# A change to a kernel

A Trainium2 kernel in raw Bass. Each change is traced through the code before it is run; then its result is given, and at the end why.

## The inputs

From the reference program:

~~~python
kernel_name = 'mk_perceiver_d2_seqx_r4_b472a0'
~~~

The reference program's inputs, by name, type and shape:

~~~text
x: float32 [1, 128, 256]
ctx_512: float32 [1, 12544, 128]
L0_xattn_Wq: float32 [256, 256]
L0_xattn_bq: float32 [256]
L0_xattn_Wk: float32 [128, 256]
L0_xattn_bk: float32 [256]
L0_xattn_Wv: float32 [128, 256]
L0_xattn_bv: float32 [256]
L0_xattn_Wo: float32 [256, 256]
L0_xattn_bo: float32 [256]
L0_attn_Wq: float32 [256, 1024]
L0_attn_Wk: float32 [256, 1024]
L0_attn_Wv: float32 [256, 1024]
L0_attn_Wo: float32 [1024, 256]
L0_attn_bo: float32 [256]
L0_ffn_ln_gamma: float32 [256]
L0_ffn_ln_beta: float32 [256]
L0_ffn_gate_w: float32 [8, 256]
L0_ffn_w1: float32 [8, 512, 256]
L0_ffn_w2: float32 [8, 256, 512]
L1_xattn_Wq: float32 [256, 256]
L1_xattn_Wkv: float32 [512, 128]
L1_xattn_Wo: float32 [256, 256]
L1_attn_Wq: float32 [256, 256]
L1_attn_Wk: float32 [256, 256]
L1_attn_Wv: float32 [256, 256]
L1_attn_Wu: float32 [256, 256]
L1_attn_Wo: float32 [256, 256]
L1_ffn_Wg: float32 [16, 256]
L1_ffn_We_gate: float32 [16, 128, 256]
L1_ffn_We_up: float32 [16, 128, 256]
L1_ffn_We_down: float32 [16, 256, 128]
L1_ffn_Ws_gate: float32 [512, 256]
L1_ffn_Ws_up: float32 [512, 256]
L1_ffn_Ws_down: float32 [256, 512]
L1_ffn_Wsg: float32 [1, 256]
~~~

## The kernel

This version passes the check below. Parts that the changes do not touch are left out, as marked.

~~~python
from contextlib import ExitStack
import concourse.bass as bass
import numpy as np
from concourse import mybir
F32 = mybir.dt.float32
BF16 = mybir.dt.bfloat16
ALU = mybir.AluOpType
ACT = mybir.ActivationFunctionType
AX = mybir.AxisListType
P = 128
D = 256
DC = D // P
CD = 128
KEYS = 12544
HEADS = 16
HD = D // HEADS
VW = HD + 1
TILES = KEYS // P
CHUNK = 1792
CHUNKS = KEYS // CHUNK
CT = CHUNK // P
UNIT = 448
UNITS = KEYS // UNIT
UPC = CHUNK // UNIT
GT = 7
GROUPS = TILES // GT
FIRST = CHUNKS + 1
GPC = CT // GT
GH = 8
BATCHES = 4
REST_SLOTS = 2
PREP = (("K", 0, 1), ("K", 1, 3), ("K", 2, 5), ("K", 3, 7), ("V", 0, 9), ("V", 1, 10), ("V", 2, 11), ("V", 3, 13))
FIRST_PREP = (("K", 0), ("K", 1), ("V", 0), ("K", 2), ("V", 1), ("K", 3), ("V", 2), ("V", 3))
V_TILES = ((0, 3), (3, 6), (6, 10), (10, 14))
V_BEFORE_MAX = 3
HALF_READ = 3
K_AT = {j: n for kind, n, j in PREP if kind == "K"}
V_AT = {j: n for kind, n, j in PREP if kind == "V"}
MAX_AHEAD = 6
EARLY = -(-MAX_AHEAD // UPC)
STACK = 6 * HD
QPART = (0, 0, 0, 1, 1, 2)
KROWS = ((0, 3), (48, 2), (80, 1))
SROWS = STACK + 3
LH, LD = 16, 64
LEPS = 1e-3
E0, F0 = 8, 512
E1, F1 = 16, 128
FS = 512
SLOTS1 = E1 + FS // F1
EPP = SLOTS1 // (GH // 2)
LN_EPS = 1e-5
_CONSTS = {"ident": P, "causal": P, "numsel": 2 * P - HD, "densel": 2 * P - HD, "blockdiag": P,
           "rev0": E0, "rev1": E1, "onecol": 31, "spread": LH * LD}
def _const_at(name):
    at = 0
    for n, w in _CONSTS.items():
        if n == name:
            return at, at + w
        at += w
# ... lines 61 to 63 left out
    def put(name, a):
        lo, hi = _const_at(name)
        out[:, lo:hi] = a
# ... lines 67 to 78 left out
def program(nc, a, out):
    ctx = ExitStack()
    with ctx:
        def sb(name, shape, dt=F32):
            return ctx.enter_context(nc.sbuf_tensor(name, shape, dt))
        sems = {}
        def sem(name):
            if name not in sems:
                sems[name] = ctx.enter_context(nc.semaphore(name))
            return sems[name]
        k_scratch = nc.dram_tensor("k_scratch", [2, HEADS, 3, HD, KEYS], BF16, kind="Internal").ap()
        v_scratch = nc.dram_tensor("v_scratch", [2 * HEADS, P, TILES * VW], F32, kind="Internal").ap()
        q_scratch = nc.dram_tensor("q_scratch", [2, 3, D, P], BF16, kind="Internal").ap()
        consts = sb("consts", [P, sum(_CONSTS.values())])
        def const(name):
            lo, hi = _const_at(name)
            return consts[:, lo:hi]
        ident, causal, blockdiag = const("ident"), const("causal"), const("blockdiag")
        numsel, densel, onecol, spread = const("numsel"), const("densel"), const("onecol"), const("spread")
# ... lines 98 to 103 left out
        wo = sb("wo", [P, 2, DC, D])
# ... lines 105 to 107 left out
        xs = sb("xs", [P, 7, D])
        xb = sb("xb", [P, 2, D])
# ... lines 110 to 113 left out
        attnT = sb("attnT", [P, DC, P])
        rden = sb("rden", [P, DC, P])
# ... lines 116 to 133 left out
        w2 = region_w[:, 0:32 * D].rearrange("p (f c) -> p f c", f=32)
# ... lines 135 to 137 left out
        o_heads = sb("o_heads", [P, HEADS, P])
        PARTS = CHUNK * 3 // 2
        VRING = GH * CT * VW
# ... lines 141 to 160 left out
        q2T = linq[:, 0:2, :]
        kvu = o_heads[:, 0:6, :].rearrange("p a b -> p (a b)")
        kvm = linq[:, 2:4, :]
        o2 = linq[:, 4:6, :].rearrange("p a b -> p (a b)")
        o2sq = linq[:, 6:8, :].rearrange("p a b -> p (a b)")
        o2T = link[:, 0:2, :]
        h1T = vbuf[:, :, :].rearrange("p a b -> p (a b)")[:, 0:20 * P].rearrange("p (e n) -> p e n", e=20)
        acc = link[:, 0:8, :].rearrange("p a b -> p (a b)").rearrange("p (s c) -> p s c", s=4)
        silu_g = probs[:, :, 0:4 * P]
        psum = ctx.enter_context(nc.psum_tensor("psum", [P, 8, 512], F32))
        bank = [psum[:, b, :] for b in range(8)]
        s_slots = [psum[:, 0:2, :].rearrange("p a b -> p (a b)"), psum[:, 2:4, :].rearrange("p a b -> p (a b)")]
        o_bank = bank[4]
        x_bank = bank[5]
        a_banks = [bank[6], bank[7]]
        block = ctx.enter_context(nc.Block())
        KREST_AHEAD, VBATCH_AHEAD = 2, BATCHES
        REDUCED_AHEAD = 2
        SPLIT_AHEAD = REST_SLOTS
        STORED_K, STORED_V = 16 * GH, 16
        def prep_use(p, c):
            return FIRST // 2 + CHUNKS * p + c - FIRST
        def halves(eng, layer, pair):
            for half in range(2):
                p = (2 * layer + half + 1) % 4
                some = lambda c: c if p else None
                first = half * (GH // 2)
                with eng.Fori(first, first + GH // 2 - 1) as i:
                    c = 2 * (i - first) + p % 2
                    pair(i, False, p, (some(c), some(c + 1)))
                pair(first + GH // 2 - 1, half == 1, p, (None if p % 2 else some(CHUNKS - 1), None))
        def batch_tiles(m):
            return range(*V_TILES[m])
        def once(eng, name, *pairs):
            for dst, src in pairs:
                eng.dma_start(dst, src).then_inc(sem(name), 16)
            return 16 * len(pairs)
        on_all = lambda v: v.rearrange("(a n) -> a n", a=1).broadcast_to([P, v.shape[0]])
        def vcols(buf, t):
            return vbuf[:, buf, t * VW:t * VW + 32]
        def stack(eng, layer, h, buf, cols, name):
            for row, parts in KROWS:
                rows = parts * HD
                eng.dma_start(kstack[row:row + rows, buf, cols],
                              k_scratch[layer, bass.ds(h, 1)].rearrange("a s d k -> (a s d) k")[0:rows, cols])\
                    .then_inc(sem(name), 16)
        @block.sync
        def _(sp):
# ... lines 209 to 211 left out
            def load_ctx(c, buf, half):
                at = half * (CHUNK // 2)
                sp.dma_start(ctx_buf[buf][:, at:at + CHUNK // 2],
                             a["ctxT"][:, bass.ds(c * CHUNK + at, CHUNK // 2)])\
                    .then_inc(sem(f"ctx_loaded{buf}_{half}"), 16)
            def store_k(p, c, g, buf):
                sp.wait_ge(sem("k_unit_split"), SPLIT_AHEAD + UPC * (g + 1))
                for h in range(GH):
                    sp.dma_start(k_scratch[p // 2, GH * (p % 2) + h, :, :, bass.ds(c * CHUNK, CHUNK)]
                                 .rearrange("s d k -> d s k"), k_parts[buf][h * HD:(h + 1) * HD])\
                        .then_inc(sem(f"k_stored{buf}"), 16)
            def store_v(p, c, g, buf):
                sp.wait_ge(sem("v_batch_done"), VBATCH_AHEAD + BATCHES * (g + 1))
                sp.dma_start(v_scratch[GH * p:GH * (p + 1), :, bass.ds(c * CT * VW, CT * VW)]
                             .rearrange("h p n -> p h n"),
                             v_ring[buf].rearrange("p h t c -> p h (t c)")).then_inc(sem(f"v_stored{buf}"), 16)
# ... lines 228 to 235 left out
            def stack_q(layer):
                sp.wait_ge(sem("q_split"), layer + 1)
                for g in range(DC):
                    sp.dma_start(q_scratch[layer, :, g * P:(g + 1) * P, :].rearrange("s r n -> r s n"), qp[:, g])\
                        .then_inc(sem("q_stored"), 16)
                sp.wait_ge(sem("q_stored"), 16 * DC * (layer + 1))
                for b, s in enumerate(QPART):
                    sp.dma_start(qstack[b * HD:(b + 1) * HD, :, :],
                                 q_scratch[layer, s].rearrange("(h d) n -> d h n", d=HD))\
                        .then_inc(sem("q_stacked"), 16)
            def after_chunk(p, c, g, buf, ahead=None):
                if ahead is not None:
                    sp.wait_ge(sem("v_in_psum"), BATCHES * (g + 1))
                    for half in range(2):
                        load_ctx(c + ahead, buf, half)
                store_k(p, c, g, buf)
                store_v(p, c, g, buf)
# ... lines 253 to 259 left out
            def load_k(layer, h, buf, c):
                stack(sp, layer, h, buf, slice(c * CHUNK, (c + 1) * CHUNK), f"k_loaded{buf}_{c}")
            def load_v(layer, h, buf):
                sp.dma_start(vbuf[:, buf, 0:TILES * VW],
                             v_scratch[bass.ds(layer * HEADS + h, 1)].rearrange("a p n -> p (a n)"))\
                    .then_inc(sem(f"v_loaded{buf}"), 16)
            def load_ones(buf):
                sp.dma_start(kstack[STACK:SROWS, buf, :], a["ones"]).then_inc(sem(f"ones_loaded{buf}"), 16)
            def second_stack_start(layer):
                for c in range(EARLY):
                    load_k(layer, 1, 1, c)
            after_chunk(0, CHUNKS - 1, CHUNKS - 1, 0, 2)
            sp.wait_ge(sem("v_in_psum"), BATCHES * FIRST)
            second_stack_start(0)
            for buf, uses in ((0, FIRST // 2), (1, FIRST // 2 - 1)):
# ... lines 275 to 279 left out
            def attention_loads(layer):
# ... lines 281 to 286 left out
                else:
                    store_v(3, 0, 3 * CHUNKS, 0)
                    store_k(3, 0, 3 * CHUNKS, 0)
                    sp.wait_ge(sem("k_in_psum"), UPC * (3 * CHUNKS + 1))
                    sp.wait_ge(sem("v_in_psum"), BATCHES * (3 * CHUNKS + 1))
                    for half in range(2):
                        load_ctx(1, 0, half)
# ... lines 294 to 304 left out
                def head(h, par, more, p, c, new_piece, extra=None):
                    g = CHUNKS * (p or 0) + c if p else None
                    for cc in range(CHUNKS):
                        if more:
                            sp.wait_ge(sem("scores_done"), (base + h) * GROUPS + GPC * (cc + 1))
                            if new_piece:
                                sp.wait_ge(sem("k_stored0"), STORED_K * (prep_use(new_piece, cc) + 2))
# ... lines 312 to 314 left out
                        if p and cc == 5 and not (isinstance(c, int) and c == CHUNKS - 1):
                            sp.wait_ge(sem("v_in_psum"), BATCHES * g + HALF_READ)
                            load_ctx(c + 1, 0, 0)
                        if extra and cc == 5:
                            extra()
                    if p:
                        if not (isinstance(c, int) and c == CHUNKS - 1):
                            sp.wait_ge(sem("v_in_psum"), BATCHES * (g + 1))
                            load_ctx(c + 1, 0, 1)
                        store_v(p, c, g, 0)
                    if more:
                        sp.wait_ge(sem("head_done"), base + h + 1)
                        if new_piece:
                            sp.wait_ge(sem("v_stored0"), STORED_V * (prep_use(new_piece, CHUNKS) + 1))
                        load_v(layer, h + 2, par)
                for half in range(2):
# ... lines 331 to 334 left out
                        def lin_in():
                            cols = bass.ds(n * (3072 // 4), 3072 // 4)
                            once(sp, "lin_weights_loaded",
                                 (lin_w[:, :, cols], a["lin_w"].rearrange("(k p) n -> p k n", p=P)[:, :, cols]))
                        def lin_out():
                            once(sp, "lin_weights_loaded",
                                 (lin_wo[:, bass.ds(2 * n, 2), :],
                                  a["lin_wo"].rearrange("(f p) c -> p f c", p=P)[:, bass.ds(2 * n, 2), :]))
                        def experts_in():
                            cols = bass.ds(n * EPP * P, EPP * P)
                            for s in range(2):
                                once(sp, "experts_loaded",
                                     (we_in[:, :, s, cols], a["we_in"][:, s, cols].rearrange("(k p) f -> p k f", p=P)))
                        def experts_out():
                            once(sp, "experts_loaded",
                                 (we_out[:, bass.ds(n * EPP, EPP), :],
                                  a["we_out"].rearrange("(e p) c -> p e c", p=P)[:, bass.ds(n * EPP, EPP), :]))
# ... lines 352 to 364 left out
                    head(2 * i, 0, half == 0, None if p % 2 else p, CHUNKS - 1, new_piece, beside[0])
                    if layer == 0 and half == 1:
                        sp.wait_ge(sem("k_stored0"), STORED_K * (prep_use(2, CHUNKS) + 1))
                        sp.wait_ge(sem("v_stored0"), STORED_V * (prep_use(2, CHUNKS) + 1))
                        once(sp, "w1_loaded", (w1[:, :, :], a["w1"].rearrange("(k p) n -> p k n", p=P)))
                    head(2 * i + 1, 1, half == 0, None, 0, new_piece, beside[1])
                    if layer == 1 and half == 0:
                        for part in range(2):
                            sp.wait_ge(sem(f"ctx_loaded0_{part}"), 16 * (prep_use(3, CHUNKS) + 1))
                        once(sp, "lin2_weights_loaded",
                             (w_q2, a["w_q2"].rearrange("(k p) n -> p k n", p=P)),
                             (w_o2, a["w_o2"].rearrange("(k p) n -> p k n", p=P)))
            attention_loads(0)
            sp.wait_ge(sem("head_done"), HEADS)
            load_ones(0)
            for c in range(CHUNKS):
                load_k(1, 0, 0, c)
            second_stack_start(1)
            w2_rows = a["w2"].rearrange("(f p) c -> p f c", p=P)
            sp.wait_ge(sem("lin_v_in_psum"), 2)
            once(sp, "w2_loaded", (w2[:, 0:24, :], w2_rows[:, 0:24, :]))
            sp.wait_ge(sem("block_out"), 2)
            once(sp, "w2_loaded", (w2[:, 24:32, :], w2_rows[:, 24:32, :]))
            for h in range(2):
                load_v(1, h, h)
            sp.wait_ge(sem("h0_in_psum"), E0)
            for half in range(2):
                load_ctx(0, 0, half)
            sp.wait_ge(sem("expert_in_psum"), E0)
            load_ones(1)
            stack_q(1)
            attention_loads(1)
            sp.wait_ge(sem("out_ready"), 1)
            sp.dma_start(out, xs[:, 6, :]).then_inc(sem("out_stored"), 16)
            sp.wait_ge(sem("out_stored"), 16)
        @block.tensor
        def _(pe):
            mm, tr = pe.matmul, pe.transpose
            def transpose_xhat(k, src, slot, b):
                for c in range(DC):
                    ins = tr(bank[b][:, c * P:(c + 1) * P], src[:, c * P:(c + 1) * P], ident)
                ins.then_inc(sem("xhatT_in_psum"), 1)
            def project_q(layer, par, b):
                for g in range(DC):
                    for c in range(DC):
                        ins = mm(bank[b][:, g * P:(g + 1) * P], wq[:, layer, c, g * P:(g + 1) * P],
                                 xhatT[:, par, c, :], start=(c == 0), stop=(c == DC - 1))
                ins.then_inc(sem("q_in_psum"), 1)
            pe.wait_ge(sem("kv_weights_loaded"), 64)
            def k_unit(p, buf, n, b):
                mm(b[:, 0:UNIT], wk[:, p * P:(p + 1) * P], ctx_buf[buf][:, n * UNIT:(n + 1) * UNIT],
                   start=True, stop=True).then_inc(sem("k_in_psum"), 1)
            def v_batch(p, buf, m, b):
                for k, t in enumerate(batch_tiles(m)):
                    ins = mm(b[:, k * P:(k + 1) * P], ctx_buf[buf][:, t * P:(t + 1) * P], wv[:, p * P:(p + 1) * P],
                             start=True, stop=True)
                ins.then_inc(sem("v_in_psum"), 1)
            def max_matmul(n, a_, qh, keys):
                pe.wait_ge(sem("unit_reduced"), REDUCED_AHEAD + n - 1)
                mm(a_banks[a_ % 2][:, 0:UNIT], qstack[0:STACK, bass.ds(qh, 1), :], keys, start=True, stop=True)\
                    .then_inc(sem("unit_in_psum"), 1)
            def first_stack_units(c, par, uses):
                pe.wait_ge(sem("q_stacked"), 96)
                pe.wait_ge(sem(f"first_stack_loaded{par}"), 48 * (uses + 1))
                for n in range(UPC):
                    max_matmul(UPC * c + n, n, 0, kstack[0:STACK, 0, bass.ds(c * CHUNK + n * UNIT, UNIT)])
            def first_prep(c, use, buf, stack=True, p=0):
                for kind, n in FIRST_PREP:
                    if kind == "K":
                        if n % 2 == 0:
                            pe.wait_ge(sem(f"ctx_loaded{buf}_{n // 2}"), 16 * (use + 1))
                        pe.wait_ge(sem("k_rest_done"), UPC * c + n + 1)
                        k_unit(p, buf, n, bank[n % 2])
                    else:
                        if stack and n == BATCHES - 1:
                            first_stack_units(c - 2, buf, use - 1)
                        pe.wait_ge(sem("v_batch_done"), BATCHES * c + n + 1)
                        v_batch(p, buf, n, bank[2 + n])
            first_prep(0, 0, 0, stack=False)
# ... lines 444 to 456 left out
            def chunk_before_layer1():
                g = 3 * CHUNKS
                for half in range(2):
                    pe.wait_ge(sem(f"ctx_loaded0_{half}"), 16 * (prep_use(3, 0) + 1))
                for m in range(BATCHES):
                    v_batch(3, 0, m, bank[4 + m])
                for n in range(UPC):
                    pe.wait_ge(sem("k_rest_done"), UPC * g + n + 1)
                    k_unit(3, 0, n, bank[2 + n % 2])
            def attention(layer):
                base = layer * HEADS
                def max_unit(h, par, a_, loads=None):
                    n = (base + h) * UNITS + a_
                    if a_ % UPC == 0:
                        pe.wait_ge(sem(f"k_loaded{par}_{a_ // UPC}"),
                                   48 * (layer * (HEADS // 2) + loads + (1 if par else 0)))
                    max_matmul(n, a_, h, kstack[0:STACK, par, a_ * UNIT:(a_ + 1) * UNIT])
                def max_row(h, par):
                    pe.wait_ge(sem("negmax_split"), base + h + 1)
                    tr(x_bank[96:99, 0:P // 2].bitcast(BF16), negparts[:, par, :], identb[:, :])\
                        .then_inc(sem("negmax_in_psum"), 1)
                def prep_beside(p, c, j):
                    g = CHUNKS * p + c
                    for at, (kind, n, beside) in enumerate(PREP):
                        if beside != j:
                            continue
                        if kind == "K" and n % 2 == 0:
                            pe.wait_ge(sem(f"ctx_loaded0_{n // 2}"), 16 * (prep_use(p, c) + 1))
                        if at == 0:
                            pe.wait_ge(sem("v_batch_done"), VBATCH_AHEAD + BATCHES * g)
                        elif PREP[at - 1][0] == "K":
                            pe.wait_ge(sem("k_rest_done"), KREST_AHEAD + UPC * g + PREP[at - 1][1] + 1)
                        else:
                            pe.wait_ge(sem("v_batch_done"), VBATCH_AHEAD + BATCHES * g + PREP[at - 1][1] + 1)
                        if kind == "K":
                            k_unit(p, 0, n, x_bank)
                        else:
                            v_batch(p, 0, n, x_bank)
                def scores(h, par, j):
                    if j == 0:
                        pe.wait_ge(sem("qstack_max_ready"), base + h + 1)
                        pe.wait_ge(sem(f"ones_loaded{par}"), 16 * (layer + 1))
                    for t in range(GT):
                        key = (j * GT + t) * P
                        ins = mm(s_slots[j % 2][:, t * P:(t + 1) * P], kstack[0:SROWS, par, key:key + P],
                                 qstack[0:SROWS, bass.ds(h, 1), :], start=True, stop=True)
                    ins.then_inc(sem("scores_done"), 1)
                def values(h, par, j, loads):
                    pe.wait_ge(sem("exp_done"), (base + h) * GROUPS + j + 1)
                    if j == 0:
                        pe.wait_ge(sem("o_copied"), base + h + 1)
                        pe.wait_ge(sem(f"v_loaded{par}"), 16 * (layer * (HEADS // 2) + loads + 1))
                        pe.wait_ge(sem("vbuf_padded"), layer + 1)
                    for t in range(GT):
                        tile, g = j * GT + t, (j * GT + t) % 4
                        ins = mm(o_bank[32 * g:32 * g + 32, 0:P], vcols(par, tile),
                                 probs[:, j % 2, t * P:(t + 1) * P], start=(tile < 4), stop=(tile >= TILES - 4))
                    if j == GROUPS - 1:
                        ins.then_inc(sem("head_done"), 1)
                pe.wait_ge(sem("k_rest_done"), KREST_AHEAD + UPC * (CHUNKS * (2 * layer + 1) + 1))
                pe.wait_ge(sem("v_batch_done"), VBATCH_AHEAD + BATCHES * (CHUNKS * (2 * layer + 1) + 1))
                pe.wait_ge(sem("q_stacked"), 96 * (layer + 1))
                if layer == 1:
# ... lines 520 to 525 left out
                def pair(i, last, p, chunks):
                    for par in range(2):
                        h = 2 * i + par
                        end = last and par == 1
                        for j in range(GROUPS):
                            if j == GROUPS - 2 and not end:
                                if chunks[par] is not None:
                                    pe.wait_ge(sem("v_batch_done"),
                                               VBATCH_AHEAD + BATCHES * (CHUNKS * p + chunks[par]) + V_BEFORE_MAX)
                                max_row(h + 1, 1 - par)
                            if j < GROUPS - 1:
                                scores(h, par, j + 1)
                            elif not end:
                                scores(h + 1, 1 - par, 0)
                            def unit(a_):
                                if a_ < UNITS and not end:
                                    max_unit(h + 1, 1 - par, a_, i + par)
                                elif a_ >= UNITS and not last:
                                    max_unit(h + 2, par, a_ - UNITS, i + 1)
                            unit(2 * j + MAX_AHEAD)
                            if chunks[par] is not None:
                                prep_beside(p, chunks[par], j)
                            unit(2 * j + 1 + MAX_AHEAD)
                            values(h, par, j, i)
                halves(pe, layer, pair)
                for g in range(DC):
                    for hh in range(8):
                        h = 8 * g + hh
                        pe.wait_ge(sem("o_copied"), 1 + base + h + 1)
                        lo = P - HD - HD * hh
                        mm(bank[g][:, 0:P], numsel[:, lo:lo + P], o_heads[:, h, :], start=(hh == 0), stop=(hh == 7))
                    for hh in range(8):
                        lo = P - HD - HD * hh
                        ins = mm(bank[2 + g][:, 0:P], densel[:, lo:lo + P], o_heads[:, 8 * g + hh, :],
                                 start=(hh == 0), stop=(hh == 7))
                    ins.then_inc(sem("o_gathered"), 1)
                pe.wait_ge(sem("attnT_ready"), layer + 1)
                pe.wait_ge(sem("mid_weights_loaded"), 16 * 11)
                for g in range(DC):
                    ins = mm(bank[6][:, 0:D], attnT[:, g, :], wo[:, layer, g, :], start=(g == 0), stop=(g == DC - 1))
                ins.then_inc(sem("block_out"), 1)
            def normed(k, b):
                pe.wait_ge(sem("xhat_ready"), k + 1 if k < 3 else k)
                transpose_xhat(k, xhat, 0, b)
            pe.wait_ge(sem("identb_ready"), 1)
            attention(0)
            normed(1, 0)
            pe.wait_ge(sem("lin_weights_loaded"), 32 * (GH // 2))
            pe.wait_ge(sem("xhatT_ready"), 2)
            for m in range(2):
                for f in range(8):
                    for c in range(DC):
                        ins = mm(bank[1 + 2 * m + f // 4][:, (f % 4) * P:(f % 4 + 1) * P],
                                 lin_w[:, c, 1024 * m + f * P:1024 * m + (f + 1) * P], xhatT[:, 1, c, :],
                                 start=(c == 0), stop=(c == DC - 1))
# ... lines 581 to 618 left out
            def expert_in0(e):
                b = 1 + e % 2
                if e >= 2:
                    pe.wait_ge(sem("h0_ready"), e - 1)
                for f in range(4):
                    for c in range(DC):
                        at = e * F0 + f * P
                        ins = mm(bank[b][:, f * P:(f + 1) * P], w1[:, c, at:at + P], xhatT[:, 0, c, :],
                                 start=(c == 0), stop=(c == DC - 1))
                ins.then_inc(sem("h0_in_psum"), 1)
            def gate_logits(w, n, b, par):
                for c in range(DC):
                    ins = mm(bank[b][:, 0:n], xhatT[:, par, c, :], w[:, c, :], start=(c == 0), stop=(c == DC - 1))
                ins.then_inc(sem("logits_in_psum"), 1)
            expert_in0(0)
            expert_in0(1)
            pe.wait_ge(sem("rn_ready"), 1)
            transpose_xhat(3, rn, 0, 3)
            pe.wait_ge(sem("xhatT_ready"), 4)
            gate_logits(gate0, E0, 0, 1)
            pe.wait_ge(sem("w2_loaded"), 32)
            for e in range(E0):
                if e >= 1 and e + 1 < E0:
                    expert_in0(e + 1)
                b = 4 + e % 4
                if e >= 4:
                    pe.wait_ge(sem("expert_mixed"), e - 3)
                pe.wait_ge(sem("h0_ready"), e + 1)
                for f in range(4):
                    ins = mm(bank[b][:, 0:D], h0T[:, 4 * e + f, :], w2[:, 4 * e + f, :], start=(f == 0), stop=(f == 3))
                ins.then_inc(sem("expert_in_psum"), 1)
            normed(4, 0)
            pe.wait_ge(sem("xhatT_ready"), 5)
            project_q(1, 0, 1)
            pe.wait_ge(sem("expert_mixed"), E0)
            chunk_before_layer1()
            attention(1)
            normed(5, 0)
# ... lines 657 to 690 left out
            def experts_in(r):
                if r >= 2:
                    pe.wait_ge(sem("h1_ready"), r - 1)
                for s in range(2):
                    for f in range(4):
                        for c in range(DC):
                            at = (4 * r + f) * P
                            ins = mm(bank[1 + 2 * (r % 2) + s][:, f * P:(f + 1) * P], we_in[:, c, s, at:at + P],
                                     xhatT[:, 0, c, :], start=(c == 0), stop=(c == DC - 1))
                    ins.then_inc(sem("gate_in_psum" if s == 0 else "up_in_psum"), 1)
            def experts_out(r):
                pe.wait_ge(sem("h1_ready"), r + 1)
# ... lines 703 to 722 left out
        def _(act):
            def std(k):
                act.wait_ge(sem("var_ready"), k + 1)
                act.activation(small[:, 10:11], small[:, 8:9], ACT.Sqrt).then_inc(sem("std_ready"), 1)
# ... lines 727 to 731 left out
            def first_part(p, g, use, buf, n, b):
                if n == 0:
                    act.wait_ge(sem(f"k_stored{buf}"), STORED_K * (use + 1))
                act.wait_ge(sem("k_in_psum"), UPC * g + n + 1)
                act.activation(k_parts[buf][:, 0, n * UNIT:(n + 1) * UNIT], b[:, 0:UNIT],
                               ACT.Identity, bias=bk[:, p:p + 1]).then_inc(sem("k1_done"), 1)
            def second_part(g, buf, n):
                act.wait_ge(sem("k_rest_done"), KREST_AHEAD + UPC * g + n + 1)
                act.activation(k_parts[buf][:, 1, n * UNIT:(n + 1) * UNIT], k_rest[:, n % REST_SLOTS, :], ACT.Copy)\
                    .then_inc(sem("k2_done"), 1)
            def two_parts(p, g, use, buf, banks):
                for n in range(UPC):
                    first_part(p, g, use, buf, n, banks[n % 2])
                    if n:
                        second_part(g, buf, n - 1)
                second_part(g, buf, UPC - 1)
            def first_stack(c, par, uses):
                act.wait_ge(sem(f"k_stored{par}"), STORED_K * (uses + 1))
                stack(act, 0, 0, 0, bass.ds(c * CHUNK, CHUNK), f"first_stack_loaded{par}")
            def first_prep(c, use, buf, p=0):
                two_parts(p, c, use, buf, bank[0:2])
                first_stack(c - 1, 1 - buf, use + buf)
# ... lines 754 to 760 left out
            def attention(layer):
                base = layer * HEADS
                def exp_group(h, j):
                    act.wait_ge(sem("scores_done"), (base + h) * GROUPS + j + 1)
                    act.activation(probs[:, j % 2, :], s_slots[j % 2][:, 0:GT * P], ACT.Exp)\
                        .then_inc(sem("exp_done"), 1)
                def put_max(h, par):
                    act.wait_ge(sem("negmax_in_psum"), base + h + 1)
                    act.activation(qstack[96:99, bass.ds(h, 1), :],
                                   x_bank[96:99, 0:P // 2].bitcast(BF16), ACT.Copy)\
                        .then_inc(sem("qstack_max_ready"), 1)
                def copy_out(h, par):
                    act.wait_ge(sem("head_done"), base + h + 1)
                    if layer == 0:
                        act.wait_ge(sem("v_stored1"), STORED_V * (FIRST // 2 + 1))
                    ins = act.activation(o_heads[:, bass.ds(h, 1), :], o_bank[:, 0:P], ACT.Copy)
                    ins.then_inc(sem("o_copied"), 1)
                if layer == 0:
                    act.sem_inc(sem("o_copied"), 1)
                if layer == 1:
                    two_parts(3, 3 * CHUNKS, prep_use(3, 0), 0, bank[2:4])
                act.wait_ge(sem("q_stacked"), 96 * (layer + 1))
                put_max(0, 0)
                def pair(i, last, p, chunks):
                    for par in range(2):
                        h = 2 * i + par
                        for j in range(1, GROUPS):
                            exp_group(h, j)
                            if j - 1 in K_AT and chunks[par] is not None:
                                c = chunks[par]
                                first_part(p, CHUNKS * p + c, prep_use(p, c), 0, K_AT[j - 1], x_bank)
                            if j == GROUPS - 2 and not (last and par == 1):
                                put_max(h + 1, 1 - par)
                        if not (last and par == 1):
                            exp_group(h + 1, 0)
                        copy_out(h, par)
                exp_group(0, 0)
                halves(act, layer, pair)
# ... lines 799 to 834 left out
        def _(pool):
            def cast(dst, src):
                return pool.tensor_tensor(dst, src, unity[:, :].broadcast_to(list(src.shape)), ALU.mult)
            pool.memset(unity[:, :], 1.0).then_inc(sem("unity_ready"), 1)
            pool.wait_ge(sem("unity_ready"), 1)
            def split_unit(g, buf, n, both=True):
                cols = slice(n * UNIT, (n + 1) * UNIT)
                rest = k_rest[:, n % REST_SLOTS, :]
                if both:
                    pool.wait_ge(sem("k_rest_done"), KREST_AHEAD + UPC * g + n + 1)
                    cast(k_parts[buf][:, 1, cols], rest).then_inc(sem("k2_done"), 1)
                pool.wait_ge(sem("k2_done"), UPC * g + n + 1)
                pool.tensor_tensor(k_parts[buf][:, 2, cols], rest, k_parts[buf][:, 1, cols], ALU.subtract)\
                    .then_inc(sem("k_unit_split"), 1)
# ... lines 849 to 853 left out
            def split_max(h, par, layer):
                n = layer * HEADS + h
                pool.wait_ge(sem("negmax_ready"), n + 1)
                cast(negparts[:, par, 0:1], negmax[:, par]).then_inc(sem("split_step"), 1)
                pool.wait_ge(sem("split_step"), 3 * n + 1)
                pool.tensor_tensor(negrest[:, par], negmax[:, par], negparts[:, par, 0:1], ALU.subtract)\
                    .then_inc(sem("split_step"), 1)
                pool.wait_ge(sem("split_step"), 3 * n + 2)
                cast(negparts[:, par, 1:2], negrest[:, par]).then_inc(sem("split_step"), 1)
                pool.wait_ge(sem("split_step"), 3 * n + 3)
                pool.tensor_tensor(negparts[:, par, 2:3], negrest[:, par], negparts[:, par, 1:2], ALU.subtract)\
                    .then_inc(sem("negmax_split"), 1)
# ... lines 866 to 869 left out
                def pair(i, last, p, chunks):
                    for par in range(2):
                        if chunks[par] is not None:
                            for n in range(UPC):
                                split_unit(CHUNKS * p + chunks[par], 0, n)
                        if not (last and par == 1):
                            split_max(2 * i + par + 1, 1 - par, layer)
                halves(pool, layer, pair)
        @block.vector
        def _(dve):
            steps = [0]
            def after(ins):
                ins.then_inc(sem("dve_step"), 1)
                steps[0] += 1
                dve.wait_ge(sem("dve_step"), steps[0])
            def stats(k, src):
                after(dve.bn_stats(small[:, 0:6], src))
                after(dve.bn_aggr(small[:, 6:8], small[:, 0:6]))
                dve.tensor_scalar(small[:, 8:9], small[:, 7:8], LN_EPS, None, ALU.add)\
                    .then_inc(sem("var_ready"), 1)
                dve.wait_ge(sem("std_ready"), k + 1)
                after(dve.reciprocal(small[:, 11:12], small[:, 10:11]))
            def layernorm(k, src):
                stats(k, src)
                dve.tensor_scalar(xhat[:, :], src, small[:, 6:7], small[:, 11:12], ALU.subtract, ALU.mult)\
                    .then_inc(sem("xhat_ready"), 1)
            def copy_xhatT(k, par, b):
                dve.wait_ge(sem("xhatT_in_psum"), k + 1)
                dve.tensor_copy(xhatT[:, par].rearrange("p c n -> p (c n)"), bank[b][:, 0:D])\
                    .then_inc(sem("xhatT_ready"), 1)
            def split_q(layer, b):
                dve.wait_ge(sem("q_in_psum"), layer + 1)
                for g in range(DC):
                    src = bank[b][:, g * P:(g + 1) * P]
                    if layer == 0:
                        ins = dve.tensor_scalar(qf[:, g, :], src, bq[:, g:g + 1], HD ** -0.5, ALU.add, ALU.mult)
                    else:
                        ins = dve.tensor_scalar(qf[:, g, :], src, HD ** -0.5, None, ALU.mult)
                after(ins)
                if layer == 1:
                    dve.wait_ge(sem("q_stored"), 16 * DC)
                after(dve.tensor_copy(qp[:, :, 0, :], qf[:, :, :]))
                after(dve.tensor_tensor(qr[:, :, :], qf[:, :, :], qp[:, :, 0, :], ALU.subtract))
                after(dve.tensor_copy(qp[:, :, 1, :], qr[:, :, :]))
                dve.tensor_tensor(qp[:, :, 2, :], qr[:, :, :], qp[:, :, 1, :], ALU.subtract)\
                    .then_inc(sem("q_split"), 1)
# ... lines 916 to 922 left out
            dve.sem_inc(sem("unit_reduced"), REDUCED_AHEAD)
            dve.sem_inc(sem("k_rest_done"), KREST_AHEAD)
            dve.sem_inc(sem("v_batch_done"), VBATCH_AHEAD)
# ... lines 926 to 928 left out
            def k_remainder(p, g, buf, n, b):
                dve.wait_ge(sem("k_unit_split"), UPC * g + n + 1)
                dve.wait_ge(sem("k1_done"), UPC * g + n + 1)
                dve.scalar_tensor_tensor(k_rest[:, n % REST_SLOTS, :], b[:, 0:UNIT], bk[:, p:p + 1],
                                         k_parts[buf][:, 0, n * UNIT:(n + 1) * UNIT],
                                         ALU.add, ALU.subtract).then_inc(sem("k_rest_done"), 1)
            def v_to_ring(p, g, use, buf, m, b):
                if m == 0:
                    dve.wait_ge(sem(f"v_stored{buf}"), STORED_V * (use + 1))
                tiles = batch_tiles(m)
                nt = len(tiles)
                dve.wait_ge(sem("v_in_psum"), BATCHES * g + m + 1)
                dve.tensor_tensor(
                    v_ring[buf][:, :, tiles[0]:tiles[0] + nt, 0:HD].rearrange("p h t d -> p t h d"),
                    b[:, 0:nt * P].rearrange("p (t h d) -> p t h d", h=GH, d=HD),
                    bv[:, p * P:(p + 1) * P].rearrange("p (a h d) -> p a h d", a=1, d=HD)
                    .broadcast_to([P, nt, GH, HD]), ALU.add).then_inc(sem("v_batch_done"), 1)
            def reduce_scores(n, par, u, b):
                dve.wait_ge(sem("unit_in_psum"), n + 1)
                dve.tensor_reduce(maxima[:, par, bass.ds(u, 1)], b[:, 0:UNIT], AX.X, ALU.max)\
                    .then_inc(sem("unit_reduced"), 1)
            def reduce_first_stack(c):
                for n in range(UPC):
                    reduce_scores(UPC * c + n, 0, UPC * c + n, a_banks[n % 2])
            def first_prep(c, use, buf, stack=True, p=0):
                for kind, n in FIRST_PREP:
                    if kind == "K":
                        k_remainder(p, c, buf, n, bank[n % 2])
                    else:
                        if stack and n == BATCHES - 1:
                            reduce_first_stack(c - 2)
                        v_to_ring(p, c, use, buf, n, bank[2 + n])
# ... lines 961 to 972 left out
            def chunk_before_layer1():
                for m in range(BATCHES):
                    v_to_ring(3, 3 * CHUNKS, prep_use(3, 0), 0, m, bank[4 + m])
                for n in range(UPC):
                    k_remainder(3, 3 * CHUNKS, 0, n, bank[2 + n % 2])
            def attention(layer):
                base = layer * HEADS
                def reduce_unit(h, par, u):
                    n = (base + h) * UNITS + u
                    reduce_scores(n, par, u, a_banks[u % 2])
                    if u == UNITS - 1:
                        dve.wait_ge(sem("unit_reduced"), REDUCED_AHEAD + n + 1)
                        dve.tensor_reduce(negmax[:, par], maxima[:, par], AX.X, ALU.max, negate=True)\
                            .then_inc(sem("negmax_ready"), 1)
                if layer == 1:
                    chunk_before_layer1()
                for u in range(UNITS - UPC if layer == 0 else 0, UNITS):
                    reduce_unit(0, 0, u)
                for u in range(MAX_AHEAD):
                    reduce_unit(1, 1, u)
                def pair(i, last, p, chunks):
                    for par in range(2):
                        h = 2 * i + par
                        for j in range(GROUPS):
                            for q in (2 * j, 2 * j + 1):
                                u = q + MAX_AHEAD
                                if u < UNITS and not (last and par == 1):
                                    reduce_unit(h + 1, 1 - par, u)
                                elif u >= UNITS and not last:
                                    reduce_unit(h + 2, par, u - UNITS)
                                if chunks[par] is None:
                                    continue
                                c = chunks[par]
                                if q % 2 and j in K_AT:
                                    k_remainder(p, CHUNKS * p + c, 0, K_AT[j], x_bank)
                                if q % 2 == 0 and j in V_AT:
                                    v_to_ring(p, CHUNKS * p + c, prep_use(p, c), 0, V_AT[j], x_bank)
                halves(dve, layer, pair)
                dve.wait_ge(sem("o_gathered"), 2 * layer + 2)
                after(dve.reciprocal(rden[:, :, :], psum[:, 2:4, 0:P]))
                dve.tensor_tensor(attnT[:, :, :], psum[:, 0:2, 0:P], rden[:, :, :], ALU.mult)\
                    .then_inc(sem("attnT_ready"), 1)
            def add_block(k, b, res, dst):
                dve.wait_ge(sem("block_out"), k)
                after(dve.tensor_tensor(dst, bank[b][:, 0:D], res, ALU.add))
            attention(0)
            dve.wait_ge(sem("mid_weights_loaded"), 16 * 11)
            after(dve.tensor_tensor(xb[:, 0, :], xs[:, 0, :], bias_rows[:, 0, :], ALU.add))
            add_block(1, 6, xb[:, 0, :], xs[:, 1, :])
            layernorm(1, xs[:, 1, :])
            dve.tensor_tensor(xb[:, 1, :], xs[:, 1, :], bias_rows[:, 1, :], ALU.add).then_inc(sem("xb_ready"), 1)
            copy_xhatT(1, 1, 0)
            for n in range(4):
                dve.wait_ge(sem("lin_qk_in_psum"), n + 1)
                dst = (linq, link)[n // 2][:, 4 * (n % 2):4 * (n % 2) + 4, :]
                dve.tensor_scalar(dst, bank[1 + n].rearrange("p (f n) -> p f n", f=4), 0.0, LEPS, ALU.max, ALU.add)\
                    .then_inc(sem("lin_qk_ready"), 1)
            by_parity = lin_aT.rearrange("p (f r) n -> p r f n", r=2)
            for f in range(2):
                dve.wait_ge(sem("lin_scores_in_psum"), f + 1)
                for r in range(2):
                    dve.tensor_tensor(by_parity[:, r, 4 * f:4 * f + 4, :],
                                      bank[1 + 2 * r + f].rearrange("p (f n) -> p f n", f=4),
                                      causal.rearrange("p (a n) -> p a n", a=1).broadcast_to([P, 4, P]), ALU.mult)\
                        .then_inc(sem("lin_aT_ready"), 1)
            dve.wait_ge(sem("lin_sums_in_psum"), 1)
            dve.reciprocal(lin_rd, bank[0][0:LH, 0:P]).then_inc(sem("lin_rsum_ready"), 1)
            dve.wait_ge(sem("lin_av_in_psum"), 1)
            for f in range(2):
                dve.wait_ge(sem("lin_spread_ready"), f + 1)
                dve.tensor_tensor(lin_oT[:, 4 * f:4 * f + 4, :], bank[5 + f].rearrange("p (f n) -> p f n", f=4),
                                  linq[:, 4 * f:4 * f + 4, :], ALU.mult).then_inc(sem("lin_oT_ready"), 1)
            dve.wait_ge(sem("xb_ready"), 1)
            add_block(2, 7, xb[:, 1, :], xs[:, 2, :])
# ... lines 1047 to 1069 left out
            def mix(n, e, b, res, dst):
                dve.wait_ge(sem("expert_in_psum"), n + 1)
                dve.scalar_tensor_tensor(dst, bank[b][:, 0:D], gates[:, 6, e:e + 1], res, ALU.mult, ALU.add)\
                    .then_inc(sem("expert_mixed"), 1)
                dve.wait_ge(sem("expert_mixed"), n + 1)
            layernorm(2, xs[:, 2, :])
            copy_xhatT(2, 0, 0)
            dve.wait_ge(sem("xhat_ready"), 3)
            stats(3, xhat[:, :])
            after(dve.tensor_scalar(rn[:, :], xhat[:, :], small[:, 6:7], small[:, 11:12], ALU.subtract, ALU.mult))
            after(dve.tensor_tensor(rn[:, :], rn[:, :], bias_rows[:, 2, :], ALU.mult))
            dve.tensor_tensor(rn[:, :], rn[:, :], bias_rows[:, 3, :], ALU.add).then_inc(sem("rn_ready"), 1)
            copy_xhatT(3, 1, 3)
            mixture_weights(0, 0, E0, const("rev0"), False)
            for e in range(E0):
                mix(e, e, 4 + e % 4, xs[:, 2, :] if e == 0 else acc[:, (e - 1) % 2, :],
                    xs[:, 3, :] if e == E0 - 1 else acc[:, e % 2, :])
            dve.memset(vbuf[:, :, TILES * VW:], 0.0).then_inc(sem("vbuf_padded"), 1)
            after(dve.memset(v_ring[0][:, :, :, HD:VW].rearrange("p h t c -> p (h t c)"), 1.0))
            layernorm(4, xs[:, 3, :])
            copy_xhatT(4, 0, 0)
            split_q(1, 1)
            attention(1)
            add_block(3, 6, xs[:, 3, :], xs[:, 4, :])
            layernorm(5, xs[:, 4, :])
            copy_xhatT(5, 1, 0)
            dve.wait_ge(sem("kvu_in_psum"), 1)
            dve.tensor_scalar(kvu[:, 0:D], bank[2][:, 0:D], 0.0, HD ** -0.5, ALU.max, ALU.mult)\
                .then_inc(sem("kv2_ready"), 1)
            dve.tensor_copy(kvu[:, D:2 * D], bank[2][:, D:2 * D]).then_inc(sem("kv2_ready"), 1)
            dve.wait_ge(sem("q2_in_psum"), 1)
            dve.tensor_scalar(q2T, bank[1][:, 0:D].rearrange("p (g n) -> p g n", g=DC), 0.0, HD ** -0.5,
                              ALU.max, ALU.mult).then_inc(sem("q2_ready"), 1)
            dve.wait_ge(sem("kv_outer_in_psum"), 1)
            for g in range(DC):
                dve.tensor_tensor(kvm[:, g, :], bank[4 + g][:, 0:P], blockdiag, ALU.mult).then_inc(sem("kvm_ready"), 1)
            dve.wait_ge(sem("o2_in_psum"), 1)
            raw = acc[:, 2, :]
            after(dve.tensor_copy(raw, bank[7][:, 0:D]))
            after(dve.scalar_tensor_tensor(o2sq, raw, 1.0 / HD, raw, ALU.mult, ALU.mult))
            dve.tensor_reduce(small[:, 40:56], o2sq.rearrange("p (h d) -> p h d", d=HD), AX.X, ALU.add)\
                .then_inc(sem("o2_sumsq_ready"), 1)
            dve.wait_ge(sem("o2_norm_ready"), 1)
# ... lines 1113 to 1117 left out
            dve.wait_ge(sem("u2_ready"), 1)
            dve.tensor_tensor(o2, o2, kvu[:, 2 * D:3 * D], ALU.mult).then_inc(sem("o2_ready"), 1)
            dve.wait_ge(sem("o2T_in_psum"), 1)
            dve.tensor_copy(o2T.rearrange("p c n -> p (c n)"), bank[0][:, 0:D]).then_inc(sem("o2T_ready"), 1)
# ... lines 1122 to 1125 left out
            def gated(r):
                dve.wait_ge(sem("silu_done"), r + 1)
                dve.wait_ge(sem("up_in_psum"), r + 1)
                dve.tensor_tensor(h1T[:, 4 * r:4 * r + 4, :], silu_g[:, r % 2, :].rearrange("p (f n) -> p f n", f=4),
                                  bank[2 + 2 * (r % 2)].rearrange("p (f n) -> p f n", f=4), ALU.mult)\
                    .then_inc(sem("h1_ready"), 1)
# ... lines 1132 to 1138 left out
            dve.scalar_tensor_tensor(xs[:, 6, :], bank[7][:, 0:D], small[:, 14:15], acc[:, (E1 - 1) % 2, :],
                                     ALU.mult, ALU.add).then_inc(sem("out_ready"), 1)
def kernel(**inputs):
    import concourse.bacc as bacc
# ... lines 1143 to 1167 left out
    for name, x in arrays.items():
# ... lines 1169 to 1171 left out
        t = nc.dram_tensor(f"in_{name}", x.shape, mybir.dt.from_np(x.dtype), kind="ExternalInput").ap()
        aps[name] = t.bitcast(BF16) if name == "ones" else t
    out = nc.dram_tensor("out", (P, D), F32, kind="ExternalOutput").ap()
# ... lines 1175 to 1178 left out
~~~

## The check

Each version is built for the chip and then run in the instruction-level simulator with its race detector on. The run must end, and the outputs must be finite and agree with the reference within bounds. A version can fail by a data race, a semaphore race, a deadlock, NaN or inf, wrong values, a read of memory that it has not written, or a refusal by the build. The simulator fills memory that was never written with NaN and refuses most reads of bytes that still belong to an earlier tile.

## Change 1, to the kernel above

~~~diff
--- before.py
+++ after.py
@@ -382,9 +382,9 @@
             second_stack_start(1)
             w2_rows = a["w2"].rearrange("(f p) c -> p f c", p=P)
             sp.wait_ge(sem("lin_v_in_psum"), 2)
-            once(sp, "w2_loaded", (w2[:, 0:24, :], w2_rows[:, 0:24, :]))
+            once(sp, "w2_start_loaded", (w2[:, 0:24, :], w2_rows[:, 0:24, :]))
             sp.wait_ge(sem("block_out"), 2)
-            once(sp, "w2_loaded", (w2[:, 24:32, :], w2_rows[:, 24:32, :]))
+            once(sp, "w2_end_loaded", (w2[:, 24:32, :], w2_rows[:, 24:32, :]))
             for h in range(2):
                 load_v(1, h, h)
             sp.wait_ge(sem("h0_in_psum"), E0)
@@ -547,22 +547,28 @@
                                 prep_beside(p, chunks[par], j)
                             unit(2 * j + 1 + MAX_AHEAD)
                             values(h, par, j, i)
+                            if end:
+                                n = 2 * (HEADS - 1)
+                                for at in range(j * n // GROUPS, (j + 1) * n // GROUPS):
+                                    gather(at // 2, at % 2)
+                def gather(h, den):
+                    g, hh = h // 8, h % 8
+                    if h == 0 and not den:
+                        pe.wait_ge(sem("mid_weights_loaded"), 16 * 11)
+                        pe.wait_ge(sem("unit_reduced"), REDUCED_AHEAD + (base + HEADS) * UNITS)
+                    if not den:
+                        pe.wait_ge(sem("o_copied"), 1 + base + h + 1)
+                    lo = P - HD - HD * hh
+                    ins = mm(a_banks[den][:, g * P:(g + 1) * P], (densel if den else numsel)[:, lo:lo + P],
+                             o_heads[:, h, :], start=(hh == 0), stop=(hh == 7))
+                    if den and hh == 7:
+                        ins.then_inc(sem("o_gathered"), 1)
                 halves(pe, layer, pair)
+                for den in range(2):
+                    gather(HEADS - 1, den)
                 for g in range(DC):
-                    for hh in range(8):
-                        h = 8 * g + hh
-                        pe.wait_ge(sem("o_copied"), 1 + base + h + 1)
-                        lo = P - HD - HD * hh
-                        mm(bank[g][:, 0:P], numsel[:, lo:lo + P], o_heads[:, h, :], start=(hh == 0), stop=(hh == 7))
-                    for hh in range(8):
-                        lo = P - HD - HD * hh
-                        ins = mm(bank[2 + g][:, 0:P], densel[:, lo:lo + P], o_heads[:, 8 * g + hh, :],
-                                 start=(hh == 0), stop=(hh == 7))
-                    ins.then_inc(sem("o_gathered"), 1)
-                pe.wait_ge(sem("attnT_ready"), layer + 1)
-                pe.wait_ge(sem("mid_weights_loaded"), 16 * 11)
-                for g in range(DC):
-                    ins = mm(bank[6][:, 0:D], attnT[:, g, :], wo[:, layer, g, :], start=(g == 0), stop=(g == DC - 1))
+                    pe.wait_ge(sem("attnT_ready"), DC * layer + g + 1)
+                    ins = mm(x_bank[:, 0:D], attnT[:, g, :], wo[:, layer, g, :], start=(g == 0), stop=(g == DC - 1))
                 ins.then_inc(sem("block_out"), 1)
             def normed(k, b):
                 pe.wait_ge(sem("xhat_ready"), k + 1 if k < 3 else k)
@@ -636,8 +642,9 @@
             transpose_xhat(3, rn, 0, 3)
             pe.wait_ge(sem("xhatT_ready"), 4)
             gate_logits(gate0, E0, 0, 1)
-            pe.wait_ge(sem("w2_loaded"), 32)
             for e in range(E0):
+                if e in (0, 6):
+                    pe.wait_ge(sem("w2_start_loaded" if e == 0 else "w2_end_loaded"), 16)
                 if e >= 1 and e + 1 < E0:
                     expert_in0(e + 1)
                 b = 4 + e % 4
@@ -1008,17 +1015,19 @@
                                 if q % 2 == 0 and j in V_AT:
                                     v_to_ring(p, CHUNKS * p + c, prep_use(p, c), 0, V_AT[j], x_bank)
                 halves(dve, layer, pair)
-                dve.wait_ge(sem("o_gathered"), 2 * layer + 2)
-                after(dve.reciprocal(rden[:, :, :], psum[:, 2:4, 0:P]))
-                dve.tensor_tensor(attnT[:, :, :], psum[:, 0:2, 0:P], rden[:, :, :], ALU.mult)\
-                    .then_inc(sem("attnT_ready"), 1)
+                for g in range(DC):
+                    cols = slice(g * P, (g + 1) * P)
+                    dve.wait_ge(sem("o_gathered"), DC * layer + g + 1)
+                    after(dve.reciprocal(rden[:, g, :], a_banks[1][:, cols]))
+                    dve.tensor_tensor(attnT[:, g, :], a_banks[0][:, cols], rden[:, g, :], ALU.mult)\
+                        .then_inc(sem("attnT_ready"), 1)
             def add_block(k, b, res, dst):
                 dve.wait_ge(sem("block_out"), k)
                 after(dve.tensor_tensor(dst, bank[b][:, 0:D], res, ALU.add))
             attention(0)
             dve.wait_ge(sem("mid_weights_loaded"), 16 * 11)
             after(dve.tensor_tensor(xb[:, 0, :], xs[:, 0, :], bias_rows[:, 0, :], ALU.add))
-            add_block(1, 6, xb[:, 0, :], xs[:, 1, :])
+            add_block(1, 5, xb[:, 0, :], xs[:, 1, :])
             layernorm(1, xs[:, 1, :])
             dve.tensor_tensor(xb[:, 1, :], xs[:, 1, :], bias_rows[:, 1, :], ALU.add).then_inc(sem("xb_ready"), 1)
             copy_xhatT(1, 1, 0)
@@ -1090,7 +1099,7 @@
             copy_xhatT(4, 0, 0)
             split_q(1, 1)
             attention(1)
-            add_block(3, 6, xs[:, 3, :], xs[:, 4, :])
+            add_block(3, 5, xs[:, 3, :], xs[:, 4, :])
             layernorm(5, xs[:, 4, :])
             copy_xhatT(5, 1, 0)
             dve.wait_ge(sem("kvu_in_psum"), 1)
~~~

### Trace

**Step 1. Hunks in order.**
- SP: the two `w2` loads get separate semaphores, `w2_start_loaded` (rows 0:24) and `w2_end_loaded` (24:32).
- PE `pair`: in the `end` head each group j also issues some `gather(at // 2, at % 2)`.
- PE `gather`: sums go to `a_banks[den][:, g*P:(g+1)*P]` (bank 6 numerators, bank 7 denominators) instead of banks 0 to 3. The `mid_weights_loaded` wait moves here, and a `unit_reduced` wait is new.
- PE output product: bank 5 (`x_bank`) replaces bank 6, with a wait on `attnT_ready` per g.
- PE expert loop: `w2_start_loaded` is waited on at e=0 and `w2_end_loaded` at e=6.
- DVE: reciprocal and product run per g, from banks 7 and 6.
- DVE: `add_block(1, 5, ...)` and `add_block(3, 5, ...)`.

**Step 2. The w2 split.** Are rows covered before they are read? Expert e reads `w2[:, 4 * e + f, :]`. e=0 reads rows 0 to 3 and e=5 reads 20 to 23, all inside the first load. e=6 reads 24 to 27 and e=7 reads 28 to 31. Each semaphore receives one DMA of 16 and is waited on at 16, which is the full count the Trainium skill asks for before data may be trusted. No printed line still uses the old name. Closed.

**Step 3. The gather schedule.** HEADS is 16, so n = 30; TILES is 98 and GT is 7, so GROUPS = 14.
- j=0 covers at in range(0, 2): gather(0,0), gather(0,1).
- j=6 covers range(12, 15): (6,0), (6,1), (7,0).
- j=7 covers range(15, 17): (7,1), (8,0).
- j=8 covers range(17, 19): (8,1), (9,0).
- j=13 covers range(27, 30): (13,1), (14,0), (14,1).

After `halves`, gather(15,0) and gather(15,1) follow. Every (h, den) occurs once. `gather` is bound before `halves` calls `pair`, and `end` is true only in the static last call, so h is a Python integer.

**Step 4. Can the gather waits block?** The last gather inside the head needs `o_copied` at 1 + base + 15. ACT reaches `copy_out(14)` after `exp_group(15, 0)`, whose scores PE issues at j=13 of head 14. No wait there on later PE work. Head 15's copy is needed only after `head_done`, which the last `values` increments. `mid_weights_loaded` is now waited on before the end of attention; its loads are in left-out lines, so nothing is concluded from them.

**Step 5. Are banks 6 and 7 free at the first gather?** The wait is `REDUCED_AHEAD + (base + HEADS) * UNITS`. UNITS = 28, so this is 2 + 448 in layer 0 and 2 + 896 in layer 1. The last reduction of head 15 has n = 447 and brings the semaphore to 450. DVE issues it in head 14 at q = 21 (u = 27). In the `end` head `unit` issues nothing. The old users of both banks are finished, and the count is reachable.

**Step 6. Accumulation flags.** Group g=0 (columns 0:128) and g=1 (128:256) share a bank, and each begins with `start=(hh == 0)`. Could g=1's start damage g=0? By the Trainium skill's PSUM page it clears the written bits of the whole bank but leaves data. In bank 6, gather(7,0) precedes gather(8,0); in bank 7, (7,1) precedes (8,1). Group 0 adds nothing afterwards, so its sums survive. Interleaved `scores` and `values` use banks 0 to 4. Values are right.

**Step 7. Who reads group 0, and when?** Gather(7,1) ends with `if den and hh == 7: ins.then_inc(sem("o_gathered"), 1)`, at j=7. DVE has no preparation in the `end` head: the last call passes `None` for par 1, and no units are left. It therefore already sits at `dve.wait_ge(sem("o_gathered"), DC * layer + g + 1)`, which is 1 in layer 0. On waking, it reads `a_banks[1][:, cols]`, bank 7 columns 0:128, and then `a_banks[0][:, cols]`, bank 6 columns 0:128.

**Step 8. What does PE do meanwhile?** The instruction after gather(7,1) is gather(8,0), writing bank 6 columns 128:256. At j=8 gather(8,1) writes bank 7 and gather(9,0) writes bank 6, and so on through h=15. Is there a PE wait on DVE's first reads? `gather` waits only on `mid_weights_loaded`, `unit_reduced` (both at h=0) and `o_copied`, which ACT raises. `attnT_ready` is waited on only after all gathers. DVE's first round waits on one group only, not both. Nothing orders DVE's two g=0 reads against PE's g=1 writes in the same banks.

The columns are disjoint, so does that help? The Trainium skill says a TensorE write and a VectorE read in one bank and quadrant collide even at disjoint columns, and asks for guarding by bank × quadrant. Both accesses span all 128 partitions. The removed code read only after `2 * layer + 2`, when all gathers were complete. This is an unordered PSUM bank conflict, in layer 0 and again in layer 1. Whether the two meet in one cycle depends on the pace of exp, but no semaphore prevents it.

**Step 9. The bank 5 product.** Before it, x_bank was read by DVE preparation, which precedes `attnT_ready` in DVE order, and by `put_max(15)`, whose `qstack_max_ready` PE awaited in `scores`. `add_block` reads bank 5 after `block_out`. `attnT_ready` reaches 2 in layer 0 and 4 in layer 1, matching `DC * layer + g + 1`. Rewriting `attnT` in layer 1 follows DVE's wait on block 1. Closed.

**Step 10. Weighing.** Addresses, counts and numerical results hold. The one fault is step 8: the early read of group 0 from banks 6 and 7 while PE is free to write group 1 there. It gives no deadlock and no wrong column. The forecast is a data race of the PSUM bank kind, first in layer 0's last head; the remaining doubt is whether disjoint columns are reported on the simulated schedule.

Verdict before the run: it fails with a data race (chance of passing: 35 in 100).

### Result

The version failed with a data race.

~~~text
PsumBankConflict: PSUM bank conflict (core 0): PE WRITE(psum) and the earlier DVE READ(psum) both use PSUM bank 7, partitions 0-31, and nothing orders them: the earlier instruction is DVE instruction #651 and engine PE is only synchronized with DVE instructions through #649.
Prior Instruction I-11419 : DVE Reciprocal wait:S[o_gathered]>=1 out=[dt.float32@rden_set:[[256, 128], [1, 128]]] in=[dt.float32@psum_set+3584:[[4096, 128], [1, 128]]]  update:S[dve_step]++1
Current Instruction I-4956 :  PE Matmult out=[dt.float32@psum_set+3712:[[4096, 128], [1, 128]]] in=[dt.float32@o_heads_set+1024:[[2048, 128], [1, 128]], dt.float32@consts_set+608:[[1943, 128], [1, 128]]] start_tensor_calc=True stop_tensor_calc=False tile_size=(128, 128) tile_position=(0, 0) 
~~~

## Trying a fix

Step 8 found this: DVE Reciprocal #651, after `o_gathered>=1`, reads bank 7 at byte 3584 while the PE Matmult writes 3712, group 1's columns; PE knows DVE only through #649. Both groups share both banks and no other four are free, so DVE must wait for all gathers.

~~~diff
--- before.py
+++ after.py
@@ -1016,7 +1016,7 @@
                                     v_to_ring(p, CHUNKS * p + c, prep_use(p, c), 0, V_AT[j], x_bank)
                 halves(dve, layer, pair)
+                dve.wait_ge(sem("o_gathered"), DC * (layer + 1))
                 for g in range(DC):
                     cols = slice(g * P, (g + 1) * P)
-                    dve.wait_ge(sem("o_gathered"), DC * layer + g + 1)
                     after(dve.reciprocal(rden[:, g, :], a_banks[1][:, cols]))
                     dve.tensor_tensor(attnT[:, g, :], a_banks[0][:, cols], rden[:, g, :], ALU.mult)\
~~~

Counts 2 and 4 arrive with gather(15, 1), the last PE write to banks 6 and 7, so both DVE rounds read finished banks. PE then writes only bank 5 until later waits on DVE results. No cycle arises, since no gather waits for `attnT_ready`. The interleaved gathers and the per-group product remain. The remaining doubt is a second fault hidden behind the first, in the earlier weight wait, the split `w2` loads or a left-out line. Chance of passing: 88 in 100.

The patched version passed the check.

The pass confirms that the single wait, `DC * (layer + 1)`, removes the conflict in the simulator; the patched version was not run on a chip. It cures the fault but gives up the overlap of DVE's group 0 work with group 1's gathers. The cause's "at byte 3584" is wrong: that is an element offset, 7 × 512. Its "must" is too strong: a PE wait on `attnT_ready` before gather(8, 0) would also order the pair.

## Why change 1 failed

The deciding rule, in the message and on the PSUM page that step 6 names, is per bank and quadrant, so disjoint columns do not help. In the kernel before the change, DVE waited for `2 * layer + 2`, after all gathers, and PE wrote nothing to the gathered banks, then 0 to 3, while DVE read them.

A chip can be harmed: the page reports error 1004 and wrong reads when the accesses overlap. Whether they overlap here was not run.

The trace in hindsight. Step 8 decided it, and the message bears it out for bank 7. The recounts hold: the 30-entry schedule puts (7,1) and (8,0) at j=7 and (8,1) at j=8, and the `unit_reduced` target is 450 in layer 0. Step 4 left `mid_weights_loaded` open because its loads are in left-out lines; the patched version keeps that wait and ends, which settles it for the simulator. Step 8's layer 1 case and its bank 6 pair were not run separately. The patched version's pass shows no second fault.

To carry over. When a single completion wait is split per group so that a reader starts early, check that the writer's next group goes to another PSUM bank or another quadrant, or that the read and the next group's writes are ordered, in either direction; disjoint columns of one bank and quadrant are not enough.
